# A change to a kernel

A Trainium2 kernel in Tile for eight cores. Each change is traced through the code before it is run; then its result is given, and at the end why.

## The inputs

From the reference program:

~~~python
kernel_name = 'mk_recurrent_d1_jaxref_r8_3ba1ff'
~~~

The reference program's inputs, by name, type and shape, before any split over the cores:

~~~text
L0_attn_hidden_states: bfloat16 [16, 256, 128]
L0_attn_w_dec_attn: bfloat16 [128, 128]
L0_attn_w_out: bfloat16 [128, 256]
L0_attn_b_out: bfloat16 [128]
L0_ffn_wqkv: bfloat16 [2, 128, 1536]
L0_ffn_q_scale: bfloat16 [2, 64]
L0_ffn_k_scale: bfloat16 [2, 64]
L0_ffn_wo: bfloat16 [2, 512, 128]
L0_ffn_ln_g: bfloat16 [2, 128]
L0_ffn_ln_b: bfloat16 [2, 128]
L0_ffn_w1: bfloat16 [2, 128, 682]
L0_ffn_b1: bfloat16 [2, 682]
L0_ffn_w2: bfloat16 [2, 341, 128]
L0_ffn_b2: bfloat16 [2, 128]
~~~

## The kernel

This version passes the check below. Parts that the changes do not touch are left out, as marked.

~~~python
from contextlib import ExitStack
import ml_dtypes
import numpy as np
from concourse import mybir
BF = mybir.dt.bfloat16
FH = mybir.dt.float16
F32 = mybir.dt.float32
AF = mybir.ActivationFunctionType
ALU = mybir.AluOpType
AX = mybir.AxisListType
ET = mybir.EngineType
EXPSET = "natural_log_exp_and_others"
# ... lines 13 to 15 left out
HALF_LN_LNS = 12.0 * float(np.log(2.0))
def input_shard_spec():
    return {"L0_attn_hidden_states": (("core_a", "core_b", "hbm"), None, None)}
def _consts():
    c = {}
    c["eye"] = np.eye(128, dtype=np.float32)
    selr = np.zeros((128, 4, 128), np.float32)
# ... lines 23 to 25 left out
    c["selr"] = selr.reshape(128, 512)
    t = np.arange(256, dtype=np.float64)
    hi = np.arange(0, 64, 2, dtype=np.float64)
# ... lines 29 to 32 left out
    tb = np.stack([np.cos(fr) * sc, np.sin(fr) * sc, np.cos(fr) / sc, np.sin(fr) / sc], 0)
    tb = tb.transpose(2, 0, 1)
    c["rope"] = np.tile(tb, (4, 1, 1)).reshape(128, 1024).astype(np.float32)
    p = np.arange(128)
    c["blk"] = (p[:, None] // 32 == np.arange(32)[None, :] // 8).astype(np.float32)
    c["avg"] = np.full((128, 128), 1.0 / 128, np.float32)
    c["cen"] = c["eye"] - 1.0 / 128
    d1 = np.where(p[None] < p[:, None], 0.0, NEG)
    d0 = d1.copy()
    d0[0, 0] = 0.0
    c["decm"] = np.concatenate([d0, d1], 1).astype(np.float32)
    mm = np.zeros((128, 256), np.float32)
    for col in range(256):
        w, i = col // 64, col % 64
        for j in range(128):
# ... lines 48 to 53 left out
            mm[j, col] = 0.0 if ok else NEG
    c["mm"] = mm
    band = np.full((64, 128), NEG, np.float32)
# ... lines 57 to 59 left out
    ms = np.zeros((128, 2, 128), np.float32)
# ... lines 61 to 66 left out
    c["masks"] = ms.reshape(128, 256)
    lm = np.zeros((128, 8, 128), np.float32)
    for h in range(8):
        lm[:64, h] = band
        lm[64 + h, h] = -1.0
        lm[72, h, :64] = NEG
    c["lm"] = lm.reshape(128, 1024)
    mg = np.zeros((128, 256), np.float32)
    for w in range(4):
        mg[:64, 64 * w : 64 * w + 64] = np.eye(64)
    mg[72, :64] = 1.0
    c["maug"] = mg
    c["swap"] = np.roll(c["eye"], 64, 0)
    return c
class Ps:
    def __init__(self, kind):
        self.kind, self.users, self.slot, self.left = kind, [], None, 0
class Op:
    def __init__(self, alts, deps, ps, tbl, release):
        self.alts, self.deps, self.ps, self.tbl, self.release = alts, deps, ps, tbl, release
class Graph:
    def __init__(self):
        self.ops = []
    def op(self, eng, cost, fn, deps=(), ps=(), tbl=None, release=0.0, alts=()):
        al = [(eng, cost, fn, [])] + [(a + ([],))[:4] if len(a) == 3 else a for a in alts]
        o = Op(al, [d for d in deps if d is not None], list(ps), tbl, release)
        o.id = len(self.ops)
        for p in o.ps:
            p.users.append(o)
            p.id = p.users[0].id * 4 + o.ps.index(p) if len(p.users) == 1 else p.id
        self.ops.append(o)
        return o
def build(E):
    G = Graph()
    op = G.op
    def PB():
        return Ps("big")
    def PM():
        return Ps("sm")
    def big(p):
        return E.big[p.slot]
    def sm(p, dt=F32):
        t = E.sm[p.slot]
        return t[:] if dt == F32 else t[:].bitcast(dt)
    def res(o, hs, up):
        r = slice(64 * up, 64 * up + 64)
        E.PE.matmul(o[r, 0:256], lhsT=E.eye[:, r], rhs=hs[:, up : 256 + up], start=False, stop=bool(up),
                    skip_group_check=True)
    xh_o, hs0, o_rs = [], [], []
    for s in range(2):
        def f(s=s):
            for i in (2 * s, 2 * s + 1):
                E.DVE.bn_stats(out=E.stt[:, i, :], in_=E.xt4[:, i, :])
            for i in (2 * s, 2 * s + 1):
                E.DVE.bn_aggr(out=E.mv[:, i, :], in_=E.stt[:, i, :])
        t = op("DVE", 0.61, f, release=2.3)
        def f(s=s):
            r = E.rs0[:, 2 * s : 2 * s + 2]
            E.ACT.activation(out=r, in_=E.mv[:, 2 * s : 2 * s + 2, 1], func=AF.Ln, bias=E.epsv[:, 0:1])
            E.ACT.activation(out=r, in_=r, func=AF.Exp, scale=-0.5)
        o_rs.append(op("ACT", 0.45, f, [t], tbl="E"))
        def f(s=s):
            for i in (2 * s, 2 * s + 1):
                E.DVE.tensor_scalar(
                    out=E.xh[:, i, :], in0=E.xt4[:, i, :], scalar1=E.mv[:, i, 0:1], scalar2=E.rs0[:, i : i + 1],
                    op0=ALU.subtract, op1=ALU.mult,
                )
        xh_o.append(op("DVE", 0.45, f, [o_rs[s]]))
        p = PM()
        def f(s=s, p=p):
            for u in range(2):
                E.PE.transpose(sm(p, FH)[:, 128 * u : 128 * u + 128], E.xh[:, 2 * s + u, :], E.eye)
        t = op("PE", 0.22, f, [xh_o[s]], [p])
        def fe(eng, up, s=s, p=p):
            if up:
                o = E.hsA[s][64:128, 1:257].rearrange("p (t u) -> p t u", u=2)
            else:
                o = E.hsA[s][0:64, 0:256].rearrange("p (t u) -> p t u", u=2)
            i_ = sm(p, FH)[64 * up : 64 * up + 64, 0:256].rearrange("p (u t) -> p t u", u=2)
            if eng == "ACT":
                E.ACT.activation(out=o, in_=i_, func=AF.Copy)
            else:
                E.DVE.tensor_copy(out=o, in_=i_)
        hs0.append([
            op("DVE", 0.33, lambda fe=fe, up=up: fe("DVE", up), [t], [p], alts=[
                ("ACT", 0.27, lambda fe=fe, up=up: fe("ACT", up))])
            for up in range(2)
        ])
    def f():
        E.DVE.tensor_copy(
            out=E.qrep[:].rearrange("p (h d) -> p h d", h=4), in_=E.qraw[:].unsqueeze(1).broadcast_to([8, 4, 32])
        )
    o_qr = op("DVE", 0.1, f, release=4.6)
    p = PM()
    def f(p=p):
        E.PE.matmul(sm(p)[:, 0:8], lhsT=E.qrep[:], rhs=E.eye[0:8, 0:8], start=True, stop=True, skip_group_check=True)
    t = op("PE", 0.1, f, [o_qr], [p])
    def f(p=p):
        E.DVE.tensor_copy(out=E.vtq[:], in_=sm(p)[:, 0:8])
        E.DVE.tensor_scalar(out=E.vtqn[:], in0=sm(p)[:, 0:8], scalar1=-1.0, scalar2=None, op0=ALU.mult)
    o_vtq = op("DVE", 0.16, f, [t], [p])
    p = PM()
    def f(p=p):
        E.PE.matmul(sm(p)[:, 0:6], lhsT=E.lrow[:], rhs=E.eye[0:6, 0:6], start=True, stop=True, skip_group_check=True)
    t = op("PE", 0.1, f, [], [p], release=7.0)
    def f(p=p):
        E.DVE.tensor_copy(out=E.vtl[:], in_=sm(p)[:, 0:6])
        E.DVE.tensor_copy(out=E.lnbb[:], in_=E.vtl[:, 2:4])
# ... lines 175 to 182 left out
                def f(l=l, qk=qk, a=a, col=col):
                    E.DVE.tensor_scalar(
                        out=E.ctab[l][:, qk, a, :], in0=E.rope[:, 2 * qk, :],
                        scalar1=E.vtq[:, col + a : col + a + 1], scalar2=None, op0=ALU.mult,
                    )
# ... lines 188 to 206 left out
            def f(l=l, a=a):
                E.POOL.tensor_copy(
                    out=E.wqp[l][:].rearrange("p (g a) (h d) -> p g a h d", a=2, h=4)[:, :, a],
                    in_=E.wq[l][:, 0:1024].rearrange("p (g h a d) -> p g a h d", g=4, h=4, a=2)[:, :, a],
                )
# ... lines 212 to 219 left out
        def f(l=l, p=p):
            for a in range(2):
                for c in range(3):
                    E.PE.matmul(sm(p)[0:114, 3 * a + c : 3 * a + c + 1], lhsT=E.w1[l][:, a, 114 * c : 114 * c + 114],
                                rhs=E.lnbb[:, l : l + 1], start=True, stop=True, skip_group_check=True)
        t = op("PE", 0.601, f, [o_vt], [p], release=12.0 + 4 * l)
        def f(l=l, p=p):
            E.DVE.tensor_tensor(out=E.b1c[:, l].rearrange("p a c -> p (a c)"), in0=sm(p)[0:114, 0:6],
                                in1=E.b1raw[:, l].rearrange("p a c -> p (a c)"), op=ALU.add)
# ... lines 229 to 239 left out
        def f(s=s, p=p):
            for u in range(2):
                E.PE.transpose(sm(p)[:, 128 * u : 128 * u + 128], E.xn[:, 2 * s + u, :], E.eyef[:])
        t = op("PE", 0.43, f, [a], [p], release=10.0)
        def f(s=s, p=p):
            E.ACT.activation(
                out=E.xT[s][:].rearrange("p (t u) -> p u t", u=2),
                in_=sm(p)[:, 0:256].rearrange("p (u t) -> p u t", u=2), func=AF.Copy,
            )
# ... lines 249 to 254 left out
        def f(s=s):
            E.POOL.tensor_copy(out=E.xb[s][:], in_=E.xT[s][:])
# ... lines 257 to 259 left out
    def f():
        E.POOL.tensor_copy(out=E.wdf[:], in_=E.wdec[:])
        E.POOL.tensor_copy(out=E.woh[:], in_=E.wout[:])
    o_wd = op("POOL", 0.7, f, release=12.0)
    p = PM()
    def f(p=p):
        for k in range(2):
            E.PE.transpose(sm(p, FH)[:, 128 * k : 128 * k + 128], E.woh[:, 128 * k : 128 * k + 128], E.eye)
    t = op("PE", 0.22, f, [o_wd], [p])
    def f(p=p):
        E.DVE.tensor_copy(out=E.wT[:].rearrange("p a b -> p (a b)"), in_=sm(p, FH)[:, 0:256])
    o_wT = op("DVE", 0.2, f, [t], [p])
    sts_o = []
    for s in range(2):
        p = PM()
        def f(s=s, p=p):
            for u in range(2):
                E.PE.transpose(sm(p, FH)[:, 128 * u : 128 * u + 128], E.xb[s][:, 128 * u : 128 * u + 128], E.eye)
        t = op("PE", 0.22, f, [xb_o[s]], [p])
        def f(s=s, p=p):
            E.DVE.tensor_copy(out=E.xnat[s][:].rearrange("p a b -> p (a b)"), in_=sm(p, FH)[:, 0:256])
# ... lines 281 to 284 left out
        def f(s=s, p=p):
            E.PE.matmul(sm(p)[:, 0:256], lhsT=E.wdf[:], rhs=E.xT[s][:], start=True, stop=True)
        t = op("PE", 0.85, f, [xT_o[s], o_wd], [p])
        def f(s=s, p=p):
            E.ACT.activation(out=E.qf[s][:], in_=sm(p)[:, 0:256], func=AF.Copy)
# ... lines 290 to 293 left out
        def f(s=s, p=p):
            x, qf, ps = E.xT[s], E.qf[s], sm(p)
            kw = dict(skip_group_check=True)
# ... lines 297 to 304 left out
            def f(s=s, p=p, u=u, sl=sl):
                E.DVE.tensor_reduce(out=E.nm[s][:, u : u + 1], in_=sm(p)[:, sl], axis=AX.X, op=ALU.max, negate=True)
            m = op("DVE", 0.2 + 0.13 * u, f, [t], [p])
            def f(s=s, p=p, u=u, sl=sl):
                E.ACT.activation(out=E.pr[s][:, sl], in_=sm(p)[:, sl], func=AF.Exp, bias=E.nm[s][:, u : u + 1],
                                 accum_out=E.nm[s][:, 2 + u : 3 + u])
# ... lines 311 to 319 left out
        def f(s=s, p=p):
            for k in range(3):
                E.PE.transpose(sm(p, FH)[:, 128 * k : 128 * k + 128], E.pr[s][:, 128 * k : 128 * k + 128], E.eye)
        t = op("PE", 0.32, f, [t], [p])
        def f(s=s, p=p):
            E.DVE.tensor_copy(out=E.prT[s][:], in_=sm(p, FH)[:, 0:384])
# ... lines 326 to 329 left out
        def f(s=s, p=p):
            pc, prT, kw = sm(p), E.prT[s], dict(skip_group_check=True)
            E.PE.matmul(pc[:, 0:128], lhsT=E.xnat[s][:, 0, :], rhs=prT[:, 0:128], start=True, stop=True, **kw)
            E.PE.matmul(pc[:, 128:256], lhsT=E.xnat[s][:, 0, :], rhs=prT[:, 128:256], start=True, stop=False, **kw)
            E.PE.matmul(pc[:, 128:256], lhsT=E.xnat[s][:, 1, :], rhs=prT[:, 256:384], start=False, stop=True, **kw)
        t = op("PE", 0.32, f, [t, o_xn], [p])
        def f(s=s, p=p):
            E.ACT.activation(out=E.cT[s][:], in_=sm(p)[:, 0:256], func=AF.Copy)
# ... lines 338 to 341 left out
        def f(s=s, p=p):
            kw = dict(skip_group_check=True)
# ... lines 344 to 351 left out
        def f(s=s, p=p):
            E.DVE.tensor_copy(out=E.so[s][:], in_=sm(p)[:, 0:256])
# ... lines 354 to 356 left out
        def f(s=s):
            E.ACT.activation(out=E.sts[s][:], in_=E.so[s][:], func=AF.Tanh)
        sts_o.append(op("ACT", 0.31, f, [t], tbl="G"))
    fin, chk, flo, fint = [], [[], []], [], []
    for s in range(2):
        hs_o = hs0[s]
        for l in range(2):
            ev, sqo = [], []
            for g in range(2):
# ... lines 366 to 374 left out
                def fe(eng, s=s, g=g, p=p):
                    o = E.qk[s][:, g].rearrange("p i a t -> p (i a t)")
                    i_ = big(p)[:].rearrange("p i t -> p (i t)")
# ... lines 378 to 383 left out
                def f(s=s, g=g, p=p):
                    E.ACT.activation(
                        out=E.sq[s][:, g].rearrange("p i a t -> p (i a t)"),
                        in_=big(p)[:].rearrange("p i t -> p (i t)"), func=AF.Square,
                    )
                def fe(eng, s=s, g=g):
                    v = E.qk[s][:, g].rearrange("p i a t -> p (i a t)")
                    getattr(E, eng).tensor_tensor(
                        out=E.sq[s][:, g].rearrange("p i a t -> p (i a t)"), in0=v, in1=v, op=ALU.mult,
                    )
                sqo.append(op("ACT", 0.904, f, [t], [p], alts=[
                    ("POOL", 2.13, lambda fe=fe: fe("POOL"), [ev[g]]), ("DVE", 0.602, lambda fe=fe: fe("DVE"), [ev[g]])]))
            vo = []
            for u in range(2):
                p = PM()
                def f(s=s, l=l, u=u, p=p):
                    E.PE.matmul(sm(p), lhsT=E.hsA[s][:, 128 * u : 128 * u + 128], rhs=E.wq[l][:, 1024:1536],
                                start=True, stop=True)
                t = op("PE", 0.43, f, hs_o, [p])
                def f(s=s, u=u, p=p):
                    E.ACT.activation(
                        out=E.val[s][:, u, :, 0:64], in_=sm(p).rearrange("p (h d) -> p h d", h=8), func=AF.Copy
                    )
# ... lines 407 to 410 left out
                vo.append(op("ACT", 0.478, f, [t], [p], alts=[("DVE", 0.6, f2)]))
            o_vsw = []
            for half in range(2):
                def fe(eng, s=s, half=half):
                    r = slice(64 * half, 64 * half + 64)
                    if eng == "ACT":
                        E.ACT.activation(out=E.vsw[s][r], in_=E.val[s][r, 1 - half], func=AF.Copy)
                    else:
                        getattr(E, eng).tensor_copy(out=E.vsw[s][r], in_=E.val[s][r, 1 - half])
                o_vsw.append(op("POOL", 0.56, lambda fe=fe: fe("POOL"), [vo[1 - half]], alts=[
                    ("DVE", 0.21, lambda fe=fe: fe("DVE")), ("ACT", 0.53, lambda fe=fe: fe("ACT"))]))
            p = PM()
            def f(s=s, p=p):
                for g in range(4):
                    for a in range(2):
                        E.PE.matmul(
                            sm(p)[32 * g : 32 * g + 32, 0:256], lhsT=E.B("blk"), rhs=E.sq[s][:, g // 2, g % 2, a, :],
                            start=(a == 0), stop=(a == 1), skip_group_check=True,
                        )
            t = op("PE", 0.42, f, sqo, [p])
            def f(s=s, p=p):
                E.DVE.tensor_scalar(out=E.r[s][:], in0=sm(p)[:, 0:256], scalar1=1e-24, scalar2=None, op0=ALU.max)
# ... lines 433 to 435 left out
            t = op("DVE", 0.33, f, [t], [p], alts=[("ACT", 0.36, f2)])
# ... lines 437 to 444 left out
            chk[s].append(t_rb)
            o_rbc = []
            for g in range(2):
                p = PM()
                def f(s=s, g=g, p=p):
                    for i in range(2):
                        k = 2 * g + i
                        E.PE.matmul(
                            sm(p)[:, 256 * i : 256 * i + 256], lhsT=E.H("selr", 128 * k, 128 * k + 128),
                            rhs=E.rb[s][:], start=True, stop=True, skip_group_check=True,
                        )
                t = op("PE", 0.43, f, [t_rb], [p])
                def fe(eng, s=s, g=g, p=p):
                    o = E.rbc[s][:, g].rearrange("p i t -> p (i t)")
                    if eng == "ACT":
# ... lines 460 to 462 left out
                o_rbc.append(op("ACT", 0.478, lambda fe=fe: fe("ACT"), [t], [p], alts=[
                    ("DVE", 0.6, lambda fe=fe: fe("DVE"))]))
            mul = []
            tc_ = [tabs[l][i][k] for i in range(2) for k in (0, 2)]
            ts_ = [tabs[l][i][k] for i in range(2) for k in (1, 3)]
            for g in range(2):
                def fe(eng, s=s, l=l, g=g):
                    getattr(E, eng).tensor_tensor(out=E.t1[s][:, g], in0=E.qk[s][:, g], in1=E.ctab[l][:], op=ALU.mult)
                a = op("DVE", 0.602, lambda fe=fe: fe("DVE"), [ev[g]] + tc_, alts=[("POOL", 2.13, lambda fe=fe: fe("POOL"))])
                def fe(eng, s=s, l=l, g=g):
                    getattr(E, eng).tensor_tensor(out=E.t2[s][:, g], in0=E.qk[s][:, g][:, :, ::-1, :], in1=E.stab[l][:],
                                                  op=ALU.mult)
                b = op("DVE", 0.602, lambda fe=fe: fe("DVE"), [ev[g]] + ts_, alts=[("POOL", 2.13, lambda fe=fe: fe("POOL"))])
# ... lines 476 to 487 stand in the diff
                    E.PE.matmul(
                        big(pp[hh // 2])[:, hh % 2, :], lhsT=E.eye,
                        rhs=E.B("mm").unsqueeze(1).broadcast_to([128, 2, 256]),
                        start=True, stop=False, skip_group_check=True,
                    )
            t0 = op("PE", 1.7, f, [t_rb], pp)
            exo = [[], []]
            for hi in range(2):
                def f(s=s, hi=hi, pp=pp):
                    def mm(hh, a, keys, qs, prow):
                        o = big(pp[hh // 2])[prow[0] : prow[1], hh % 2, 256 * hi + qs[0] : 256 * hi + qs[1]]
                        E.PE.matmul(
                            o, lhsT=E.qkr[s][32 * hh : 32 * hh + 32, hi, 1, a, keys[0] : keys[1]],
                            rhs=E.qkr[s][32 * hh : 32 * hh + 32, hi, 0, a, qs[0] : qs[1]],
                            start=False, stop=(a == 1), skip_group_check=True,
                        )
                    for a in range(2):
                        for hh in range(4):
                            mm(hh, a, (0, 128), (0, 128), (0, 128))
                    for a in range(2):
                        for hh in range(4):
                            mm(hh, a, (128, 256), (192, 256), (0, 128))
                    for a in range(2):
                        for hh in range(4):
                            mm(hh, a, (128, 192), (128, 192), (0, 64))
                            mm(hh, a, (64, 128), (128, 192), (64, 128))
                t = op("PE", 0.75, f, [t0, mul[hi]], pp)
                for X in range(2):
                    def f(s=s, X=X, hi=hi, p=pp[X]):
                        E.ACT.activation(
                            out=E.pT[s][:, 2 * X : 2 * X + 2, hi], in_=big(p)[:, :, 256 * hi : 256 * hi + 256],
                            func=AF.Exp, scale=8.0,
                        )
                    exo[hi].append(op("ACT", 0.478, f, [t], [pp[X]], tbl="E"))
            no = []
            for hi in range(2):
                p = PB()
                pt = PM()
                def f(s=s, hi=hi, p=p):
                    pT, val, vsw, pb = E.pT[s], E.val[s], E.vsw[s], big(p)
                    kw = dict(start=True, stop=True, skip_group_check=True)
                    for hh in range(4):
                        h, o = 4 * hi + hh, slice(65 * hh, 65 * hh + 65)
                        E.PE.matmul(pb[:, 0, o], lhsT=pT[:, hh, hi, 0:128], rhs=val[:, 0, h, :], **kw)
                    for hh in range(4):
                        h, o = 4 * hi + hh, slice(65 * hh, 65 * hh + 65)
                        E.PE.matmul(pb[0:64, 1, o], lhsT=pT[:, hh, hi, 128:192], rhs=vsw[:, h, :], **kw)
                        E.PE.matmul(pb[64:128, 1, o], lhsT=pT[:, hh, hi, 192:256], rhs=val[:, 1, h, :], **kw)
                t = op("PE", 0.62, f, exo[hi] + o_vsw + vo, [p])
                def f(s=s, l=l, hi=hi, p=p):
                    ov = big(p)[:, :, 0:260].rearrange("p u (h d) -> p u h d", h=4)
# ... lines 539 to 545 left out
                chk[s].append(t)
                def f(s=s, hi=hi, p=pt):
                    pov = sm(p, FH).rearrange("p (c t) -> p c t", c=4)
                    for X in range(2):
                        for u in range(2):
                            E.PE.transpose(pov[:, X, 128 * u : 128 * u + 128],
                                           E.on[s][:, u, hi, 128 * X : 128 * X + 128], E.eye)
                t = op("PE", 0.43, f, [t], [pt])
                def fe(eng, s=s, hi=hi, p=pt):
                    o = E.oT[s][:, 2 * hi : 2 * hi + 2].rearrange("p c t -> p (c t)")
                    i_ = sm(p, FH)[:, 0:512]
                    if eng == "ACT":
                        E.ACT.activation(out=o, in_=i_, func=AF.Copy)
                    else:
                        E.DVE.tensor_copy(out=o, in_=i_)
                no.append(op("ACT", 0.478, lambda fe=fe: fe("ACT"), [t], [pt], alts=[
                    ("DVE", 0.33, lambda fe=fe: fe("DVE"))]))
            p = PM()
            t = None
            for hi in range(2):
                def f(s=s, l=l, hi=hi, p=p):
                    for c in (2 * hi, 2 * hi + 1):
                        E.PE.matmul(sm(p)[:, 0:256], lhsT=E.wo[l][:, c, :], rhs=E.oT[s][:, c, :], start=(c == 0),
                                    stop=False, skip_group_check=True)
                    if hi:
# ... lines 571 to 592 stand in the diff
            def f(s=s, p=p):
                E.PE.matmul(sm(p)[:, 256:512], lhsT=E.B("avg"), rhs=E.s2[s][:], start=True, stop=True, skip_group_check=True)
            t = op("PE", 0.22, f, [t], [p])
            def f(s=s, p=p):
                E.ACT.activation(out=E.rst[s][:], in_=sm(p)[:, 256:512], func=AF.Ln, bias=E.epsv[:, 0:1])
                E.ACT.activation(out=E.rst[s][:], in_=E.rst[s][:], func=AF.Exp, scale=-0.5)
            t = op("ACT", 0.82, f, [t], [p], tbl="E")
            def f(s=s, l=l, p=p):
                E.DVE.scalar_tensor_tensor(out=E.hn[s][:], in0=sm(p)[:, 0:256], scalar=E.vtl[:, l : l + 1],
                                           in1=E.rst[s][:], op0=ALU.mult, op1=ALU.mult)
            o_hn = op("DVE", 0.335, f, [t, o_vt], [p])
            pg, pa = PB(), PB()
            def ffn_mm(s, l, a, p):
                pbf = big(p)[:].rearrange("p b t -> p (b t)")
                for c in range(3):
                    E.PE.matmul(pbf[0:114, 256 * c : 256 * c + 256], lhsT=E.w1[l][:, a, 114 * c : 114 * c + 114],
                                rhs=E.hn[s][:], start=(c != 1), stop=True, skip_group_check=True)
            tg = op("PE", 0.64, lambda s=s, l=l, p=pg: ffn_mm(s, l, 1, p), [o_hn], [pg])
            ta = op("PE", 0.64, lambda s=s, l=l, p=pa: ffn_mm(s, l, 0, p), [o_hn], [pa])
            hgo = []
            for c in range(3):
                def f(s=s, l=l, c=c, p=pg):
                    pbf = big(p)[:].rearrange("p b t -> p (b t)")
                    E.ACT.activation(out=E.gl[s][:, c], in_=pbf[0:114, 256 * c : 256 * c + 256], func=AF.Gelu,
                                     bias=E.b1c[:, l, 1, c : c + 1])
                t = op("ACT", 0.358, f, [tg, b1c_o[l]], [pg], tbl="G")
                def f(s=s, l=l, c=c, p=pa):
                    pbf = big(p)[:].rearrange("p b t -> p (b t)")
                    E.DVE.scalar_tensor_tensor(
                        out=E.hg[s][:, c], in0=pbf[0:114, 256 * c : 256 * c + 256], scalar=E.b1c[:, l, 0, c : c + 1],
                        in1=E.gl[s][:, c], op0=ALU.add, op1=ALU.mult,
                    )
                hgo.append(op("DVE", 0.396, f, [t, ta, b1c_o[l]], [pa]))
            if l == 0:
                p = PM()
                def f(s=s, l=l, p=p):
# ... lines 629 to 637 stand in the diff
                    b = E.vtl[64 * up : 64 * up + 64, 4 + l : 5 + l]
                    if eng == "ACT":
                        E.ACT.activation(out=o, in_=i_, func=AF.Identity, bias=b)
                    else:
                        E.DVE.tensor_scalar(out=o, in0=i_, scalar1=b, scalar2=None, op0=ALU.add)
                hs_o = [
                    op("DVE", 0.331, lambda fe=fe, up=up: fe("DVE", up), [t], [p], alts=[
                        ("ACT", 0.358, lambda fe=fe, up=up: fe("ACT", up))])
                    for up in range(2)
                ]
            else:
                p = PM()
# ... lines 650 to 671 stand in the diff
                def f(s=s):
                    E.DVE.scalar_tensor_tensor(out=E.gw[s][:], in0=E.th[s][:], scalar=1.0, in1=E.sts[s][:],
                                               op0=ALU.add, op1=ALU.mult)
                b = op("DVE", 0.335, f, [a, sts_o[s]])
                def f(s=s, p=p):
                    E.DVE.scalar_tensor_tensor(out=E.gu[s][:], in0=sm(p)[:, 0:256], scalar=0.5, in1=E.gw[s][:],
                                               op0=ALU.mult, op1=ALU.mult)
                    E.DVE.tensor_tensor(out=E.mine[s][:, 0:256], in0=E.gu[s][:], in1=E.xtok[:, s, :], op=ALU.add)
                t = op("DVE", 0.67, f, [b, t], [p])
                def f(s=s):
                    rec = E.recs[:, s].rearrange("p l x k -> p (l x k)")
                    E.DVE.tensor_reduce(out=E.flg[:, s, 2:3], in_=rec, axis=AX.X, op=ALU.min, negate=True)
                    E.DVE.tensor_reduce(out=E.flg[:, s, 3:4], in_=rec, axis=AX.X, op=ALU.max)
                flo.append(op("DVE", 0.2, f, chk[s]))
                t = [t]
                fint.append(t)
    sf = op("POOL", 3.4, lambda: E.sendf(), flo)
    def f():
        E.DVE.tensor_tensor(
            out=E.fl[:], in0=E.flga[:], in1=E.thr[:].rearrange("p s k -> p (s k)").unsqueeze(1).broadcast_to([128, 8, 8]),
            op=ALU.is_le,
        )
        E.DVE.tensor_reduce(out=E.fm[:], in_=E.fl[:].rearrange("p r k -> p (r k)"), axis=AX.X, op=ALU.min)
    t = op("DVE", 0.3, f, [sf])
    p = PM()
    def f(p=p):
        E.PE.matmul(sm(p)[0:1, 0:1], lhsT=E.fm[:], rhs=E.val[0][:, 0, 0, 64:65], start=True, stop=True,
                    skip_group_check=True)
    t = op("PE", 0.08, f, [t], [p])
    def f(p=p):
        E.DVE.tensor_copy(out=E.fi[:], in_=sm(p)[0:1, 0:1])
    t = op("DVE", 0.08, f, [t], [p])
    for s in range(2):
        fin.append(op("POOL", 0.1, lambda s=s: E.send(s), fint[s] + [t]))
    return G.ops
def slow_path(tc, E, consts, outs_view):
    nc = tc.nc
    ACT, DVE, POOL, PE, SP = E.ACT, E.DVE, E.POOL, E.PE, E.SP
    with ExitStack() as es:
        cst = es.enter_context(tc.tile_pool(name="slow", bufs=1))
# ... lines 712 to 723 left out
        maug, hsA, val, vst, qkr = [], [], [], [], []
        maug.append(cst.tile([128, 256], BF, name="smaug"))
        hsA.append(cst.tile([128, 256], FH, name="shs"))
        val.append(cst.tile([128, 2, 8, 65], FH, name="sval"))
        vst.append(cst.tile([128, 2, 8, 65], FH, name="svst"))
        qkr.append(cst.tile([128, 2, 2, 2, 320], FH, name="sqkr"))
        for t in (maug, hsA, val, vst, qkr):
            t.append(t[0])
        DVE.tensor_copy(out=maug[0][:], in_=C("maug"))
        POOL.memset(hsA[0][64:128, 0:1], 0.0)
        POOL.memset(val[0][:, :, :, 64:65], 1.0)
        POOL.memset(vst[0][:, :, :, 64:65], 1.0)
        POOL.memset(vst[0][0:64, 0], 0.0)
        POOL.memset(qkr[0][:, 1, :, :, 0:64], 0.0)
        eye = C("eye")
        kw = dict(skip_group_check=True)
# ... lines 740 to 742 left out
        def attention(l, s, x):
            shift(hsA[s], x)
            qk = wk.tile([128, 2, 2, 2, 256], FH, name="sqk")
            sq = wk.tile([128, 4, 2, 256], BF, name="ssq")
            for i in range(2):
                pb = psbig()
                for g in range(2):
                    for a in range(2):
                        PE.matmul(pb[:, g, 256 * a : 256 * a + 256], lhsT=E.wqp[l][:, 2 * (2 * i + g) + a, :],
                                  rhs=hsA[s][:], start=(a == 0), stop=(a == 1), **kw)
# ... lines 753 to 841 left out
            for u in range(2):
                pb = psbig()
                for hi in range(2):
                    for hh in range(4):
                        for par in range(2):
                            w, h = 2 * u + par, 4 * hi + hh
                            V = val[s] if par else vst[s]
                            PE.matmul(pb[64 * par : 64 * par + 64, hi, 65 * hh : 65 * hh + 65],
                                      lhsT=pT[:, hh, hi, 64 * w : 64 * w + 64], rhs=V[:, u, h, :],
                                      start=True, stop=True, **kw)
# ... lines 852 to 857 left out
            for u in range(2):
                for c in range(4):
                    PE.transpose(pov[:, c, 128 * u : 128 * u + 128], on[:, u, 128 * c : 128 * c + 128], E.eye)
# ... lines 861 to 868 left out
        def feedforward(l, s, x1):
            shift(hsA[s], x1)
            pc = pssm()
            PE.matmul(pc[:, 0:256], lhsT=E.H("cen"), rhs=hsA[s][:], start=True, stop=True)
# ... lines 873 to 875 left out
            PE.matmul(pvv[:, 0:256], lhsT=E.B("avg"), rhs=s2[:], start=True, stop=True)
# ... lines 877 to 883 left out
            for a in (1, 0):
                pbf = psbig()[:].rearrange("p b t -> p (b t)")
                for c in range(3):
                    PE.matmul(pbf[0:114, 256 * c : 256 * c + 256], lhsT=E.w1[l][:, a, 114 * c : 114 * c + 114],
                              rhs=hn[:], start=(c != 1), stop=True, **kw)
                pbs.append(pbf)
# ... lines 890 to 892 left out
            for c in range(3):
                sl = slice(256 * c, 256 * c + 256)
# ... lines 895 to 898 left out
        for s in range(2):
            x = E.xT[s]
            for l in range(2):
# ... lines 902 to 912 left out
                for u in range(2):
                    o = pw[:, 128 * u : 128 * u + 128]
                    for c in range(3):
                        PE.matmul(o, lhsT=hg[:, c, u:256:2], rhs=E.w2[1][:, c, :], start=(c == 0), stop=False, **kw)
                    PE.matmul(o, lhsT=x1[:, u:256:2], rhs=E.eyef[:], start=False, stop=False, **kw)
                    PE.matmul(o, lhsT=E.onesrow[:, 0:128], rhs=E.brow[:, 1, :], start=False, stop=True, **kw)
# ... lines 919 to 926 left out
            col.wait_inc(col.sems[0], 32, acquire=[e[:] for e in E.every])
        for s in range(2):
            SP.dma_start(out=outs_view[:, s], in_=E.every[s][:])
SLOTS = {"big": 3, "sm": 2}
ORDER = [
# ... lines 932 to 979 stand in the diff
    ACT, DVE, POOL, PE, SP = nc.scalar, nc.vector, nc.gpsimd, nc.tensor, nc.sync
    hid = ins["L0_attn_hidden_states"]
    wdec_d, wout_d, bout_d = ins["L0_attn_w_dec_attn"], ins["L0_attn_w_out"], ins["L0_attn_b_out"]
    wqkv_d, qs_d, ks_d = ins["L0_ffn_wqkv"], ins["L0_ffn_q_scale"], ins["L0_ffn_k_scale"]
    wo_d, lng_d, lnb_d = ins["L0_ffn_wo"], ins["L0_ffn_ln_g"], ins["L0_ffn_ln_b"]
    w1_d, b1_d, w2_d, b2_d = ins["L0_ffn_w1"], ins["L0_ffn_b1"], ins["L0_ffn_w2"], ins["L0_ffn_b2"]
    out = outs[0]
    cc = _consts()
    def pack(order, dt, name):
        off, n = {}, 0
        for k in order:
            off[k] = (n, n + cc[k].shape[1])
            n += cc[k].shape[1]
        return off, n, nc.inline_tensor(np.concatenate([cc[k] for k in order], 1).astype(dt), name=name)
    offh, nh, ch_d = pack(["eye", "cen", "selr"], np.float16, "chc")
    offb, nb, cb_d = pack(["blk", "avg", "decm", "mm"], ml_dtypes.bfloat16, "cbc")
    rope_d = nc.inline_tensor(cc["rope"].astype(np.float16), name="ropec")
    offs, ns, cs_d = pack(["eye", "selr", "masks", "lm", "swap", "maug"], ml_dtypes.bfloat16, "csc")
    slow_c = dict(off=offs, n=ns, cb=cs_d)
    eyef_d = nc.inline_tensor(cc["eye"].astype(np.float32), name="eyefc")
    class Env:
        pass
    E = Env()
    E.relu = set()
    E.ACT, E.DVE, E.POOL, E.PE, E.SP = ACT, DVE, POOL, PE, SP
# ... lines 1005 to 1008 left out
    with ExitStack() as es:
        cst = es.enter_context(tc.tile_pool(name="cst", bufs=1))
# ... lines 1011 to 1023 left out
        E.big = [psp.tile([128, 2, 512], F32, name=f"big{i}") for i in range(SLOTS["big"])]
        E.sm = [psp.tile([128, 512], F32, name=f"sm{i}") for i in range(SLOTS["sm"])]
        T([128, 2, 256], BF, "xtok")
        SP.dma_start(out=E.xtok[:], in_=hid.rearrange("s (p u) d -> p s (u d)", u=2))
        ch = cst.tile([128, nh], FH, name="ch")
        ACT.dma_start(out=ch[:], in_=ch_d[:, :])
# ... lines 1030 to 1032 left out
        cb = cst.tile([128, nb], BF, name="cb")
        ACT.dma_start(out=cb[:], in_=cb_d[:, :])
# ... lines 1035 to 1046 left out
        POOL.dma_start(out=E.qraw[0:4, :], in_=qs_d.rearrange("l (a d) -> (l a) d", a=2))
        POOL.dma_start(out=E.qraw[4:8, :], in_=ks_d.rearrange("l (a d) -> (l a) d", a=2))
        SP.dma_start(out=E.lrow[0:2, :], in_=lng_d[:, :])
        SP.dma_start(out=E.lrow[2:4, :], in_=lnb_d[:, :])
        POOL.dma_start(out=E.lrow[4:6, :], in_=b2_d[:, :])
        T([128, 4], F32, "epsv")
        T([1, 256], BF, "onesrow")
        T2([128, 257], FH, "hsA")
        T2([128, 257], FH, "hsF")
# ... lines 1056 to 1070 left out
        DVE.memset(E.b1raw[:], 0.0)
        for l in range(2):
            DVE.memset(E.w1[l][:, :, 341:342], 0.0)
            DVE.memset(E.w2[l][96:114, 2, :], 0.0)
        DVE.memset(E.onesrow[:], 1.0)
        DVE.memset(E.thr[:, :, 0:2], 5e4)
# ... lines 1077 to 1085 stand in the diff
        for l in range(2):
            if l == 1:
                SP.dma_start(out=E.wq[1][:], in_=wqkv_d[1])
            SP.dma_start(out=E.wo[l][:], in_=wo_d[l].rearrange("(c p) d -> p c d", p=128))
            SP.dma_start(out=E.w1[l][:, :, 0:341], in_=w1_d[l].rearrange("d (a f) -> d a f", a=2))
# ... lines 1091 to 1101 left out
        def H(k, a=0, b=None):
            lo, hi = offh[k]
            return ch[:, lo + a : (hi if b is None else lo + b)]
        def B(k, a=0, b=None):
            lo, hi = offb[k]
            return cb[:, lo + a : (hi if b is None else lo + b)]
        E.H, E.B, E.eye = H, B, H("eye")
        E.xt4 = E.xtok[:].rearrange("p s (u d) -> p (s u) d", u=2)
# ... lines 1110 to 1151 left out
        def send(s):
# ... lines 1153 to 1156 left out
            box["n"].append(s)
# ... lines 1158 to 1162 left out
        def warm(n, kind, slot):
            for _ in range(n):
                t = E.sm[slot][:] if kind == "sm" else E.big[slot][:, 0, :]
                PE.matmul(t, lhsT=E.wz[:, 0:128], rhs=E.wz[:], start=True, stop=True, skip_group_check=True)
        E.send, E.sendf = send, sendf
# ... lines 1168 to 1181 left out
~~~

## The check

Each version is built for the chip and then run in the instruction-level simulator with its race detector on. The run must end, and the outputs must be finite and agree with the reference within bounds. A version can fail by a data race, a semaphore race, a deadlock, NaN or inf, wrong values, a read of memory that it has not written, or a refusal by the build. The simulator fills memory that was never written with NaN and refuses most reads of bytes that still belong to an earlier tile. Tile gives a tile its slot at its first write; tiles of one tag take their slots in the order in which the code first writes them, while other ready work may be reordered; a deadlock over slots is found when the kernel is built.

## Change 1, to the kernel above

~~~diff
--- before.py
+++ after.py
@@ -476,12 +476,13 @@
                 def fe(eng, s=s, g=g):
                     getattr(E, eng).tensor_tensor(out=E.t1[s][:, g], in0=E.t1[s][:, g], in1=E.t2[s][:, g], op=ALU.add)
                 c = op("DVE", 0.602, lambda fe=fe: fe("DVE"), [a, b], alts=[("POOL", 2.13, lambda fe=fe: fe("POOL"))])
-                def f(s=s, g=g):
-                    E.DVE.tensor_tensor(
+                def fe(eng, s=s, g=g):
+                    getattr(E, eng).tensor_tensor(
                         out=E.qkr[s][:, g], in0=E.t1[s][:, g],
                         in1=E.rbc[s][:, g].unsqueeze(2).broadcast_to([128, 2, 2, 256]), op=ALU.mult,
                     )
-                mul.append(op("DVE", 0.602, f, [c, o_rbc[g]]))
+                mul.append(op("DVE", 0.602, lambda fe=fe: fe("DVE"), [c, o_rbc[g]], alts=[
+                    ("POOL", 2.13, lambda fe=fe: fe("POOL"))]))
             pp = [PB(), PB()]
             def f(s=s, pp=pp):
                 for hh in range(4):
@@ -571,22 +572,21 @@
                         res(sm(p), E.hsA[s], 0)
                         res(sm(p), E.hsA[s], 1)
                 t = op("PE", 0.45 + 0.6 * hi, f, [no[hi], t] + hs_o, [p])
-            def fe(eng, up, s=s, p=p):
-                o = E.hsF[s][64:128, 1:257] if up else E.hsF[s][0:64, 0:256]
-                i_ = sm(p)[64 * up : 64 * up + 64, 0:256]
+            def fe(eng, s=s, p=p):
+                o = E.hsF[s][:, 1:257]
+                i_ = sm(p)[:, 0:256]
                 if eng == "ACT":
                     E.ACT.activation(out=o, in_=i_, func=AF.Copy)
                 else:
                     E.DVE.tensor_copy(out=o, in_=i_)
-            hf = [
-                op("DVE", 0.331, lambda fe=fe, up=up: fe("DVE", up), [t], [p], alts=[
-                    ("ACT", 0.264, lambda fe=fe, up=up: fe("ACT", up))])
-                for up in range(2)
-            ]
+            hf = [op("DVE", 0.331, lambda fe=fe: fe("DVE"), [t], [p], alts=[("ACT", 0.264, lambda fe=fe: fe("ACT"))])]
             p = PM()
             def f(s=s, p=p):
-                E.PE.matmul(sm(p)[:, 0:256], lhsT=E.H("cen"), rhs=E.hsF[s][:, 0:256], start=True, stop=True, skip_group_check=True)
-            t = op("PE", 0.22, f, hf, [p])
+                for up in range(2):
+                    r = slice(64 * up, 64 * up + 64)
+                    E.PE.matmul(sm(p)[:, 0:256], lhsT=E.H("cen")[r, :], rhs=E.hsF[s][r, 1 - up : 257 - up],
+                                start=(up == 0), stop=(up == 1), skip_group_check=True)
+            t = op("PE", 0.5, f, hf, [p])
             def f(s=s, p=p):
                 E.ACT.activation(out=E.s2[s][:], in_=sm(p)[:, 0:256], func=AF.Square)
             t = op("ACT", 0.264, f, [t], [p])
@@ -629,9 +629,9 @@
                     for c in range(3):
                         E.PE.matmul(sm(p)[:, 0:256], lhsT=E.w2[l][:, c, :], rhs=E.hg[s][:, c, :], start=(c == 0),
                                     stop=False, skip_group_check=True)
-                    res(sm(p), E.hsF[s], 0)
-                    res(sm(p), E.hsF[s], 1)
-                t = op("PE", 1.15, f, hgo, [p])
+                    E.PE.matmul(sm(p)[:, 0:256], lhsT=E.eye, rhs=E.hsF[s][:, 1:257], start=False, stop=True,
+                                skip_group_check=True)
+                t = op("PE", 0.9, f, hgo, [p])
                 def fe(eng, up, s=s, l=l, p=p):
                     o = E.hsA[s][64:128, 1:257] if up else E.hsA[s][0:64, 0:256]
                     i_ = sm(p)[64 * up : 64 * up + 64, 0:256]
@@ -650,22 +650,19 @@
                 def f(s=s, p=p):
                     kw = dict(skip_group_check=True)
                     for u in range(2):
-                        E.PE.matmul(sm(p)[:, 128 * u : 128 * u + 64], lhsT=E.hsF[s][:, u:256:2],
-                                    rhs=E.eye[:, 0:64], start=(u == 0), stop=False, **kw)
+                        E.PE.matmul(sm(p)[:, 128 * u : 128 * u + 128], lhsT=E.hsF[s][:, 1 + u : 257 : 2],
+                                    rhs=E.eye, start=(u == 0), stop=False, **kw)
                     for u in range(2):
                         E.PE.matmul(sm(p)[:, 128 * u : 128 * u + 128], lhsT=E.onesrow[:, 0:128], rhs=E.brow[:, 1, :],
                                     start=False, stop=False, **kw)
-                t0 = op("PE", 0.5, f, hf, [p])
+                t0 = op("PE", 0.55, f, hf, [p])
                 def f(s=s, p=p):
                     for u in range(2):
                         o = sm(p)[:, 128 * u : 128 * u + 128]
                         for c in range(3):
                             E.PE.matmul(o, lhsT=E.hg[s][:, c, u:256:2], rhs=E.w2[1][:, c, :], start=False,
-                                        stop=False, skip_group_check=True)
-                    for u in range(2):
-                        E.PE.matmul(sm(p)[:, 128 * u + 64 : 128 * u + 128], lhsT=E.hsF[s][:, u + 1 : 257 : 2],
-                                    rhs=E.eye[:, 64:128], start=False, stop=True, skip_group_check=True)
-                t = op("PE", 0.85, f, hgo + [t0], [p])
+                                        stop=(c == 2), skip_group_check=True)
+                t = op("PE", 0.66, f, hgo + [t0], [p])
                 def f(s=s, p=p):
                     E.ACT.activation(out=E.th[s][:], in_=sm(p)[:, 0:256], func=AF.Tanh, scale=0.5)
                 a = op("ACT", 0.264, f, [t], [p], tbl="G")
@@ -932,48 +929,47 @@
     (0, 0), (6, 0), (1, 0), (7, 0), (2, 0), ('warm', 8, 'big', 0), (3, 0), (26, 0), (12, 0), (8, 0), (4, 1), (13,
     0), (41, 0), (5, 1), (25, 1), (14, 0), ('warm', 2, 'big', 0), (9, 0), (86, 0), (18, 0), (34, 1), (17, 0), (36,
     1), (94, 0), (23, 0), (24, 0), (89, 0), (11, 1), (22, 0), (45, 0), (10, 1), (21, 0), (20, 0), (87, 0), (95, 1),
-    ('warm', 1, 'big', 2), (221, 0), (19, 1), ('warm', 1, 'big', 2), (92, 0), (88, 2), (106, 1), (213, 0), (90, 0),
-    (222, 1), (93, 0), (91, 2), ('warm', 1, 'big', 0), (15, 0), (214, 0), (110, 0), ('warm', 1, 'big', 0), (98, 0),
-    (105, 1), (16, 0), (99, 1), (215, 2), ('warm', 1, 'big', 0), (46, 0), (100, 0), (42, 0), (47, 1), (216, 0), (43,
-    1), (96, 1), (217, 0), (103, 0), (109, 0), (48, 0), (219, 0), (113, 0), (49, 0), (97, 1), (111, 0), (104, 0),
-    (232, 1), (220, 0), (112, 0), (101, 0), (218, 0), (54, 0), (102, 1), (117, 0), (107, 0), (55, 0), (225, 0),
-    (119, 0), (56, 0), (233, 1), (226, 0), (118, 0), (108, 0), (227, 0), (71, 0), (59, 0), (114, 0), (57, 0), (236,
-    0), (72, 0), (124, 0), (58, 0), (234, 1), (237, 0), (73, 0), (116, 0), (115, 0), (125, 0), (60, 0), (120, 0),
-    (76, 0), (29, 1), (228, 0), (74, 0), (240, 0), (121, 0), (238, 1), (229, 0), (77, 0), (235, 0), (126, 0), (75,
-    0), (127, 1), ('warm', 1, 'big', 2), (230, 0), (61, 0), (122, 0), (231, 0), (241, 0), (223, 0), (123, 1), (224,
-    0), (69, 0), (239, 0), (242, 0), (128, 0), (129, 0), (44, 0), (243, 0), (70, 0), (78, 0), (38, 0), (62, 0),
-    (244, 0), (131, 1), (63, 0), (130, 1), (52, 0), (245, 0), (132, 0), (247, 0), (53, 0), (133, 0), (246, 0), (248,
-    0), (134, 0), (27, 0), (135, 0), (251, 0), (28, 0), (30, 0), (33, 1), (249, 0), (136, 0), (250, 0), (252, 0),
-    ('warm', 1, 'big', 0), (64, 0), (137, 0), (65, 0), (79, 0), (35, 0), (31, 0), (253, 0), (80, 0), (254, 1),
-    ('warm', 1, 'big', 2), (255, 0), (81, 0), (256, 0), (143, 0), (82, 1), (141, 0), (50, 0), (138, 0), (258, 1),
-    (51, 0), (257, 1), (37, 1), (139, 0), (32, 0), ('warm', 1, 'big', 1), (259, 0), (142, 0), (66, 0), (260, 0),
-    (140, 0), (261, 0), (67, 1), (144, 0), ('warm', 1, 'big', 1), (145, 0), (147, 0), (262, 0), (146, 0), ('warm',
-    3, 'big', 1), (151, 0), (263, 0), (148, 0), (152, 1), (39, 0), (68, 0), (149, 0), (264, 0), (153, 2), (171, 1),
-    (83, 0), (266, 0), (40, 0), (265, 0), (150, 2), (270, 0), (84, 1), (267, 0), ('warm', 1, 'sm', 0), (160, 0),
-    (268, 0), (271, 0), (161, 1), (269, 0), (168, 1), (172, 0), ('warm', 3, 'big', 0), (272, 0), (154, 0), (273, 0),
-    (162, 0), (274, 0), (167, 0), (173, 1), ('warm', 2, 'big', 0), (278, 0), (155, 0), (156, 0), (169, 0), (279, 0),
-    (275, 0), (157, 1), (163, 0), (276, 0), (280, 2), (165, 0), (158, 0), (166, 1), (299, 1), (277, 0), ('warm', 1,
-    'big', 1), (175, 0), (174, 0), (164, 0), (287, 0), (179, 0), (170, 0), (288, 1), (180, 0), (298, 1), (159, 1),
-    (294, 0), (289, 0), ('warm', 3, 'big', 2), (176, 0), (295, 0), (281, 0), (177, 0), (290, 0), (296, 0), (178, 0),
-    (302, 0), (291, 1), (300, 1), (181, 0), (282, 0), (297, 0), (186, 0), (286, 2), (292, 0), (187, 0), (303, 0),
-    (293, 0), (283, 0), (305, 0), (301, 0), (182, 0), (304, 0), (188, 0), (183, 0), (284, 0), (306, 0), (285, 1),
-    (307, 0), (184, 0), (189, 1), (309, 0), (308, 0), (185, 1), (310, 0), ('warm', 1, 'sm', 0), (313, 0), (190, 0),
-    (212, 0), (311, 0), (314, 0), (191, 0), (312, 0), (339, 0), (192, 1), (315, 0), (340, 0), (193, 1), (316, 1),
-    ('warm', 1, 'big', 1), (317, 0), (194, 0), (318, 0), (195, 0), (196, 0), (320, 0), (197, 0), (319, 0), ('warm',
-    3, 'big', 1), (321, 0), (322, 0), (198, 0), ('warm', 2, 'big', 1), (323, 0), (200, 0), (341, 0), (324, 0), (199,
-    0), (342, 0), (325, 0), (343, 0), ('warm', 3, 'big', 2), (326, 0), (207, 0), (203, 0), (201, 0), (204, 0), (205,
-    0), (202, 0), (330, 0), ('warm', 4, 'sm', 1), (327, 0), (206, 0), (328, 0), (85, 0), (331, 0), (208, 0), (332,
-    0), (329, 0), (334, 0), (209, 0), (333, 0), (210, 0), ('warm', 1, 'big', 1), (335, 0), (211, 0), (336, 0), (344,
-    0), (337, 0), (338, 0), (345, 0)
+    ('warm', 1, 'big', 2), (219, 0), (19, 1), ('warm', 1, 'big', 2), (92, 0), (88, 2), (106, 1), (211, 0), (90, 0),
+    (220, 1), (93, 0), (91, 2), ('warm', 1, 'big', 0), (15, 0), (212, 0), (110, 0), ('warm', 1, 'big', 0), (98, 0),
+    (105, 1), (16, 0), (99, 1), (213, 2), ('warm', 1, 'big', 0), (46, 0), (100, 0), (42, 0), (47, 1), (214, 0), (43,
+    1), (96, 1), (215, 0), (103, 0), (109, 0), (48, 0), (217, 0), (113, 0), (49, 0), (97, 1), (111, 0), (104, 0),
+    (230, 1), (218, 0), (112, 0), (101, 0), (216, 0), (54, 0), (102, 1), (117, 0), (107, 0), (55, 0), (223, 0),
+    (119, 0), (56, 0), (231, 1), (224, 0), (118, 0), (108, 0), (225, 0), (71, 0), (59, 0), (114, 0), (57, 0), (234,
+    0), (72, 0), (124, 0), (58, 0), (232, 1), (235, 0), (73, 0), (116, 0), (115, 0), (125, 0), (60, 0), (120, 0),
+    (76, 0), (29, 1), (226, 0), (74, 0), (238, 0), (121, 0), (236, 1), (227, 0), (77, 0), (233, 0), (126, 0), (75,
+    0), (127, 1), ('warm', 1, 'big', 2), (228, 0), (61, 0), (122, 0), (229, 0), (239, 0), (221, 0), (123, 1), (222,
+    0), (69, 0), (237, 0), (240, 0), (128, 0), (129, 0), (44, 0), (241, 0), (70, 0), (78, 0), (38, 0), (62, 0),
+    (242, 0), (130, 1), (63, 0), (52, 0), (131, 0), (243, 0), (53, 0), (245, 0), (132, 0), (244, 0), (246, 0), (133,
+    0), (27, 0), (134, 0), (249, 0), (28, 0), (30, 0), (33, 1), (247, 0), (135, 0), (248, 0), (250, 0), ('warm', 1,
+    'big', 0), (64, 0), (136, 0), (65, 0), (79, 0), (35, 0), (31, 0), (251, 0), (80, 0), (252, 1), ('warm', 1,
+    'big', 2), (253, 0), (81, 0), (254, 0), (142, 0), (82, 1), (140, 0), (50, 0), (137, 0), (255, 1), (51, 0), (138,
+    0), (37, 1), (256, 0), (32, 0), (66, 0), (141, 0), (257, 0), (139, 0), (258, 0), (67, 1), (143, 0), ('warm', 2,
+    'big', 1), (144, 0), (146, 0), (259, 0), (145, 0), ('warm', 3, 'big', 1), (150, 0), (260, 0), (147, 0), (151,
+    1), (39, 0), (68, 0), (261, 0), (148, 0), (152, 2), (170, 1), (83, 0), (40, 0), (263, 0), (262, 0), (149, 2),
+    (267, 0), (84, 1), (264, 0), ('warm', 1, 'sm', 0), (159, 0), (265, 0), (268, 0), (160, 1), (167, 1), (266, 0),
+    (171, 0), ('warm', 3, 'big', 0), (269, 0), (153, 0), (270, 0), (161, 0), (271, 0), (166, 0), (172, 1), ('warm',
+    2, 'big', 0), (275, 0), (154, 0), (155, 0), (168, 0), (272, 0), (276, 0), (156, 1), (162, 0), (273, 0), (164,
+    0), (277, 2), (157, 0), (165, 1), (296, 1), (274, 0), ('warm', 1, 'big', 1), (174, 0), (173, 0), (163, 0), (284,
+    0), (178, 0), (169, 0), (285, 1), (179, 0), (295, 1), (158, 1), (291, 0), (286, 0), ('warm', 3, 'big', 2), (175,
+    0), (292, 0), (278, 0), (176, 0), (287, 0), (293, 0), (177, 0), (299, 0), (297, 1), (288, 1), (180, 0), (279,
+    0), (294, 0), (185, 0), (283, 2), (289, 0), (186, 0), (300, 0), (290, 0), (280, 0), (302, 0), (298, 0), (181,
+    0), (301, 0), (187, 0), (182, 0), (281, 0), (303, 0), (282, 1), (304, 0), (183, 0), (188, 1), (306, 0), (305,
+    0), (184, 1), (307, 0), ('warm', 1, 'sm', 0), (310, 0), (189, 0), (210, 0), (308, 0), (311, 0), (190, 0), (309,
+    0), (335, 0), (312, 0), (191, 0), (336, 0), (313, 1), (314, 0), (192, 0), (315, 0), (193, 0), (194, 0), (316,
+    0), (195, 0), ('warm', 1, 'big', 1), (317, 0), (318, 0), (196, 0), ('warm', 2, 'big', 1), (319, 0), (337, 0),
+    (197, 0), (320, 0), (198, 0), (338, 0), (321, 0), (339, 0), ('warm', 2, 'big', 2), (322, 0), (205, 0), (201, 0),
+    (199, 0), (202, 0), (203, 0), (200, 0), (326, 0), ('warm', 3, 'sm', 1), (323, 0), (204, 0), (324, 0), (85, 0),
+    (327, 0), (206, 0), (328, 0), (325, 0), (330, 0), (207, 0), (329, 0), (208, 0), ('warm', 1, 'big', 0), (331, 0),
+    (209, 0), (332, 0), (333, 0), (340, 0), (334, 0), (341, 0)
 ]
 PSLOT = {
-    12: 0, 36: 0, 52: 1, 60: 0, 108: 0, 156: 0, 168: 1, 184: 0, 200: 1, 208: 0, 216: 1, 224: 1, 248: 0, 256: 1, 264:
-    0, 276: 0, 284: 0, 292: 0, 316: 0, 324: 1, 332: 1, 344: 0, 356: 1, 368: 1, 376: 1, 392: 1, 404: 0, 412: 0, 452:
-    1, 453: 2, 480: 2, 488: 1, 496: 0, 504: 1, 512: 1, 528: 1, 548: 0, 552: 2, 580: 0, 592: 0, 604: 1, 616: 0, 624:
-    1, 640: 0, 652: 0, 660: 1, 700: 1, 701: 0, 728: 0, 736: 1, 744: 0, 752: 0, 760: 0, 776: 1, 796: 0, 800: 1, 828:
-    0, 852: 2, 864: 0, 876: 1, 884: 0, 900: 0, 912: 1, 920: 0, 960: 1, 961: 0, 988: 2, 996: 0, 1004: 1, 1012: 1,
-    1020: 0, 1036: 1, 1056: 2, 1060: 1, 1088: 1, 1100: 2, 1112: 0, 1124: 0, 1132: 1, 1148: 1, 1160: 1, 1168: 0,
-    1208: 2, 1209: 1, 1236: 0, 1244: 1, 1252: 2, 1260: 1, 1268: 0, 1284: 0, 1304: 2, 1308: 0, 1336: 1, 1368: 1
+    12: 0, 36: 0, 52: 1, 60: 0, 108: 1, 156: 0, 168: 1, 184: 0, 200: 0, 208: 1, 216: 1, 224: 1, 248: 0, 256: 0, 264:
+    0, 276: 0, 284: 0, 292: 0, 316: 1, 324: 0, 332: 1, 344: 0, 356: 1, 368: 1, 376: 1, 392: 1, 404: 0, 412: 0, 452:
+    1, 453: 2, 480: 2, 488: 1, 496: 0, 504: 1, 512: 1, 524: 0, 544: 0, 548: 2, 576: 0, 588: 0, 600: 1, 612: 0, 620:
+    1, 636: 0, 648: 0, 656: 1, 696: 1, 697: 0, 724: 0, 732: 1, 740: 0, 748: 0, 756: 0, 768: 1, 788: 1, 792: 0, 820:
+    0, 844: 2, 856: 0, 868: 1, 876: 0, 892: 0, 904: 1, 912: 0, 952: 1, 953: 0, 980: 2, 988: 1, 996: 1, 1004: 0,
+    1012: 1, 1024: 1, 1044: 2, 1048: 1, 1076: 1, 1088: 2, 1100: 0, 1112: 0, 1120: 1, 1136: 1, 1148: 1, 1156: 0,
+    1196: 2, 1197: 1, 1224: 0, 1232: 1, 1240: 2, 1248: 1, 1256: 0, 1268: 0, 1288: 2, 1292: 1, 1320: 1, 1352: 1
 }
 def kernel(tc, ins, outs):
     nc = tc.nc
@@ -1077,9 +1073,9 @@
         DVE.memset(E.thr[:, :, 2:3], -1e-30)
         DVE.memset(E.thr[:, :, 3:4], 1e25)
         for s in range(2):
-            for t in (E.hsA[s], E.hsF[s]):
-                DVE.memset(t[64:128, 0:1], 0.0)
-                DVE.memset(t[0:64, 256:257], 0.0)
+            DVE.memset(E.hsA[s][64:128, 0:1], 0.0)
+            DVE.memset(E.hsA[s][0:64, 256:257], 0.0)
+            DVE.memset(E.hsF[s][:, 0:1], 0.0)
             DVE.memset(E.val[s][:, :, :, 64:65], 1.0)
         POOL.dma_start(out=E.brow[:, 0, :], in_=bout_d.rearrange("(o d) -> o d", o=1))
         POOL.dma_start(out=E.brow[:, 1, :], in_=b2_d[1:2, :])
~~~

### Trace

1. Hunks in order.
- Hunk 1: the `mul` op gains a POOL alternative writing `E.qkr[s][:, g]` from `E.t1` and `E.rbc`.
- Hunk 2: `hf` becomes one op that writes `E.hsF[s][:, 1:257]` from `sm(p)[:, 0:256]`. The centring product becomes two matmuls, on `hsF` rows 0:64 and 64:128, into one `sm` tile.
- Hunk 3: the layer-0 residual becomes one identity matmul.
- Hunk 4: the layer-1 residual becomes two full-width matmuls placed first in the group, and the trailing pair goes.
- Hunk 5: `ORDER` and `PSLOT` are renumbered.
- Hunk 6: the zero fill of `hsF` becomes column 0 on all 128 partitions.

2. Hunk 1: is the operand legal on POOL? `E.t1[s]` is written by SBUF-side tensor ops. `E.rbc[s]` is the copy taken out of PSUM by `o_rbc`. `E.qkr[s]` is read by PE as `lhsT` and `rhs`, so it lies in SBUF. The Trainium skill's GPSIMD page forbids PSUM, and no operand here is in PSUM. The dependencies `[c, o_rbc[g]]` are unchanged, and the wait across engines follows from the accesses to the tiles. This place closes.

3. Hunk 5, op counts: each (s, l) pair loses one op, since the two `hf` ops become one. Four pairs give 345 - 4 = 341, and the last entry of the new list is `(341, 0)`. The first centring op was 132 (key 528) and is now 131 (key 524). The result of the first output projection keeps key 512, op 128, in slot 1.
The new order there is `(130, 1), (63, 0), (52, 0), (131, 0)`. Op 130 reads slot 1 on ACT, op 52 (key 208, slot 1) then overwrites it, and op 131 uses slot 0. The slot-0 tenant key 248 (op 62) is followed by op 63, listed before 131. For this stretch the slots agree. The helper that consumes the list is left out.

4. Hunks 2 and 6: which columns of `hsF` hold what? The copy puts token t of all 128 channels at column t + 1, so t = 0 lands at 1 and t = 255 at 256. Column 0 is zeroed by `DVE.memset(E.hsF[s][:, 0:1], 0.0)`. The tile is `T2([128, 257], FH, "hsF")`, so columns 0..256 all have a writer, and column 256 no longer needs a memset.

5. Values of the centring pair. For up = 0, `r` = 0:64 and the columns are 1:257, so column t gives token t. For up = 1, `r` = 64:128 and the columns are 0:256, so column t gives token t - 1, with zero at t = 0. That is what the removed layout gave in `hsF[:, 0:256]`. `cen[r, :]` is [64, 128], the operands start at partitions 0 and 64 on both sides, and the sum over the two halves is the full contraction. The first has `start` true and clears the bits; the second accumulates. Arithmetically the hunk is right.

6. Is the pair also ordered on PSUM? The two instructions are:
`lhsT=E.H("cen")[r, :], rhs=E.hsF[s][r, 1 - up : 257 - up]`, with output `sm(p)[:, 0:256]` both times.
The first has K = 64 at partition 0, so it occupies array rows 0-63. The second has K = 64 at partition 64, so it occupies rows 64-127. These are two different row tiles of one tiling mode. Both write the same 128 partitions × 256 fp32 columns, 1 KiB of one 2 KiB bank, in all four quadrants.

7. What could order them? They sit next to each other in one function, with no other engine in between, so only the PE queue stands between them. The Trainium skill's PSUM page says different row tiles cannot access one bank at the same time, and that software must synchronise them. It reports that two TensorE writes from different row tiles into one bank × quadrant raise the collision error at four or more columns per matmul; here there are 256. Its tensor-engine page says that matmuls in different row groups run concurrently, starting about 4 ns apart. They complete in program order, but that does not keep their write streams apart. Tile gives two PE instructions queue order only, which does not cover row tiles, so it adds no semaphore.

8. Does the surrounding code treat row tiles the same way? In the score op, `E.qkr[s][32 * hh : 32 * hh + 32, ...]` uses four row tiles, with outputs `big(pp[hh // 2])[..., hh % 2, ...]`. Heads 0, 1, 2, 3 go to pp[0] bank 0, pp[0] bank 1, pp[1] bank 0 and pp[1] bank 1, so no two row tiles share a bank. The two `a` passes stay within one row tile. The mask fill there uses K = 128, which covers every row. `res` splits the output partitions with K = 128, so those are column tiles. The new centring pair is therefore the only place in the printed lines where disjoint row tiles meet in one bank.

9. How often is it met? The pair runs for s = 0, 1 and l = 0, 1. The first trip is op 131 (s = 0, l = 0, `sm` slot 0), and the last is the same construct for s = 1, l = 1. No branch avoids it, as it lies on the main path in every layer.

10. Hunk 3: `lhsT=E.eye, rhs=E.hsF[s][:, 1:257]` adds unshifted token t to all 128 outputs at K = 128. The earlier `res` with `up` offsets produced the same values from the shifted layout. `start=False, stop=True` ends the group that `c == 0` opened. Correct.

11. Hunk 4: `hsF[:, 1 + u : 257 : 2]` gives columns 1, 3, ..., 255 for u = 0 and 2, 4, ..., 256 for u = 1, 128 each, which are the even and odd tokens. `start=(u == 0)` clears the whole bank. For u = 1, columns 128:256 find clear bits and overwrite. The bias and `w2` products then accumulate, and `stop=(c == 2)` marks the last one. The bias uses K = 1 at row 0 beside K = 128 matmuls, whose rows include row 0, so those row groups overlap rather than being disjoint. Values are right.

12. Reuse of `hsF` in layer 1: the new copy follows layer 0's reads through the chain residual, `hs_o`, attention, projection, `hf`. Closed by that data chain.

13. Weighing. Values, initialisation, slot numbers and the POOL operands hold up. What remains is the centring pair: two row tiles write the same bank and quadrants with queue order alone, on every schedule and first at op 131. It would show as an unordered PSUM access rather than as wrong arithmetic. The remaining doubt is whether the check models concurrency between row tiles. The forecast is a PSUM conflict reported as a data race.

Verdict before the run: it fails with a data race (chance of passing: 30 in 100).

### Result

The version failed with a data race.

~~~text
concourse.bass_interp.WorkerRaceCondition: Worker process crashed during simulation: 1 (exit code 1), 2 (exit code 1), 3 (exit code 1), 4 (exit code 1), 5 (exit code 1), 6 (exit code 1), 7 (exit code 1), 8 (exit code 1)
Worker 1 raised bass_rust.PsumBankConflict: PSUM bank conflict (core 0): PE WRITE(sm0_105) and the earlier PE WRITE(sm0_105) both use PSUM bank 6, partitions 0-31, and nothing orders them: the earlier instruction is PE instruction #514 and engine PE is only synchronized with PE instructions through #444. PSUM collision: two Tensor Engine matmuls from different row tiles (stationary operands at SBUF partitions 0 and 64, tiling mode 64x128) write the same PSUM bank quadrant (partitions 0-127 and 0-127) without ordering. The PE array runs different row tiles of one tiling mode concurrently; on tr [cut]
Prior Instruction I-661 :  PE Matmult wait:S[DVE_88]>=86 out=[dt.float32@sm0_105_set:[[512, 128], [1, 256]]] in=[dt.float16@hsF0_141_set+1:[[257, 64], [1, 256]], dt.float16@ch_109_set+128:[[768, 64], [1, 128]]] start_tensor_calc=True stop_tensor_calc=False tile_size=(64, 128) tile_position=(0, 0) ldweights=False  layer=timed_kernel
Current Instruction I-662 :  PE Matmult out=[dt.float32@sm0_105_set:[[512, 128], [1, 256]]] in=[dt.float16@hsF0_141_set+16448:[[257, 64], [1, 256]], dt.float16@ch_109_set+49280:[[768, 64], [1, 128]]] start_tensor_calc=False stop_tensor_calc=True tile_size=(64, 128) tile_position=(64, 0) ldweights=False  update:S[PE_88]+=2 layer=timed_kernel
Prior Instruction Traceback:
File "kernel.py", line 1173, in kernel
o.alts[e[1]][2]()
File "kernel.py", line 587, in f
E.PE.matmul(sm(p)[:, 0:256], lhsT=E.H("cen")[r, :], rhs=E.hsF[s][r, 1 - up : 257 - up],
~~~

## Trying a fix

Steps 6 and 7 found it. I-661 and I-662 are the centring pair, tile positions (0, 0) and (64, 0) in mode 64x128, both writing `sm0_105`, bank 6. The repair needs one row tile: K = 128 with zero-padded halves of `cen`. The message is cut after "on tr".

~~~diff
--- before.py
+++ after.py
@@ -38,4 +38,5 @@
     c["avg"] = np.full((128, 128), 1.0 / 128, np.float32)
     c["cen"] = c["eye"] - 1.0 / 128
+    c["cenz"] = np.concatenate([c["cen"] * (p[:, None] < 64), c["cen"] * (p[:, None] >= 64)], 1)
     d1 = np.where(p[None] < p[:, None], 0.0, NEG)
     d0 = d1.copy()
@@ -584,6 +585,5 @@
             def f(s=s, p=p):
                 for up in range(2):
-                    r = slice(64 * up, 64 * up + 64)
-                    E.PE.matmul(sm(p)[:, 0:256], lhsT=E.H("cen")[r, :], rhs=E.hsF[s][r, 1 - up : 257 - up],
+                    E.PE.matmul(sm(p)[:, 0:256], lhsT=E.H("cenz", 128 * up, 128 * up + 128), rhs=E.hsF[s][:, 1 - up : 257 - up],
                                 start=(up == 0), stop=(up == 1), skip_group_check=True)
             t = op("PE", 0.5, f, hf, [p])
@@ -988,5 +988,5 @@
             n += cc[k].shape[1]
         return off, n, nc.inline_tensor(np.concatenate([cc[k] for k in order], 1).astype(dt), name=name)
-    offh, nh, ch_d = pack(["eye", "cen", "selr"], np.float16, "chc")
+    offh, nh, ch_d = pack(["eye", "cen", "selr", "cenz"], np.float16, "chc")
     offb, nb, cb_d = pack(["blk", "avg", "decm", "mm"], ml_dtypes.bfloat16, "cbc")
     rope_d = nc.inline_tensor(cc["rope"].astype(np.float16), name="ropec")
~~~

Both matmuls now cover all 128 rows, so queue order suffices. The zero rows cancel the half that the other product supplies, and columns 0 to 256 of `hsF` are written and finite. `ch` grows from 768 to 1024 fp16 columns, 512 bytes per partition, which likely fits. The first race stopped the run early, so a later slot clash or a value error in layer 1 could still show, though the trace closed those places. Chance of passing: 87 in 100.

The patched version passed the check.

The run confirms the cure: both centring matmuls span all 128 rows, the values agree with the reference, and the larger `ch` fits. No later fault showed in layer 1. The patched version was not run on a chip. The merged copy and its layout stay; given up are the 64-row operands and 512 bytes per partition. The printed lines show no other place to mend.

## Why change 1 failed

The deciding rule is on the Trainium skill's PSUM page: different row tiles of one tiling mode can run at the same time, so two of them must not write one bank × quadrant unsynchronised. Before the change one matmul over all 128 rows, with `rhs=E.hsF[s][:, 0:256]`, did the centring, so no second row tile existed.

The fault is real on trn2: for such a pair of writes the same page reports error 1004, measured at four or more fp32 columns per matmul.

The trace in hindsight. The forecast was right. Steps 6 and 7 decided it, and they hold.

Step 8 holds too: a `[128, 2, 512]` F32 tile takes 4096 bytes per partition, two banks of 2 KiB, so the four heads of the score op sit one per bank over the two tiles of `pp`.

Step 3 rested in part on the left-out consumer of `ORDER`; the patched version keeps the new lists and passes, which bears the step out. The doubt in step 13, whether the check models concurrent row tiles, is settled: it does.

To carry over. When matmuls take their operands from different partition ranges, as the halves of a split contraction do, check whether they are different row tiles of one tiling mode that write the same PSUM bank and quadrant, in the same columns or in others, with only the PE queue between them.
